# Guarding the prefetch of paired projection weights in a hand-synchronised adaLN attention and FFN kernel

A Trainium2 kernel in raw Bass, reviewed for correctness before it was run.

## The reference

~~~python
import numpy as np
import jax
import jax.numpy as jnp
def _softmax(x, axis=-1):
    return jax.nn.softmax(x, axis=axis)
def _gelu(x):
    return jax.nn.gelu(x, approximate=True)
def _silu(x):
    return jax.nn.silu(x)
def _sigmoid(x):
    return jax.nn.sigmoid(x)
def _layernorm(x, axis=-1, eps=1e-05):
    m = jnp.mean(x, axis=axis, keepdims=True)
    v = jnp.var(x, axis=axis, keepdims=True)
    return (x - m) / jnp.sqrt(v + eps)
def _scatter_add(tgt, idx, src, axis=0):
    return tgt.at[idx].add(src)
def _segment_sum(src, seg, n):
    return jax.ops.segment_sum(src, seg, n)
kernel_name = 'mk_adaln_d1_jaxref_r4_592ea4'
def setup_inputs(seed: int=0):
    np.random.seed(seed)
    _w = jnp.asarray
    def _L0_attn_setup():
        import jax, jax.numpy as jnp
        import numpy as np
        B, S, D = (2, 512, 256)
        H, DH = (16, 64)
        DQL, DKVL = (128, 128)
        DR = 64
        TOPK = 64
        LN_EPS = 1e-05
        ROPE_BASE = 10000.0
        def _rope_tables(seq_len, dim):
            inv_freq = 1.0 / ROPE_BASE ** (np.arange(0, dim, 2, dtype=np.float32) / dim)
            t = np.arange(seq_len, dtype=np.float32)
            freqs = np.outer(t, inv_freq)
            cos = np.concatenate([np.cos(freqs), np.cos(freqs)], -1)[:, ::2]
            sin = np.concatenate([np.sin(freqs), np.sin(freqs)], -1)[:, ::2]
            return (jnp.asarray(cos), jnp.asarray(sin))
        def _apply_rope_subspace(x, d_rope):
            s = x.shape[-2]
            cos, sin = _rope_tables(s, d_rope)
            xr, xp = (x[..., :d_rope], x[..., d_rope:])
            e, o = (xr[..., 0::2], xr[..., 1::2])
            rot = jnp.stack([e * cos - o * sin, e * sin + o * cos], axis=-1).reshape(xr.shape)
            return jnp.concatenate([rot, xp], axis=-1)
        def _reference_tuple_inner(x, w_down_q, w_down_kv, w_up_q, w_up_k, w_up_v, w_out, ln_scale, ln_bias):
            b, s, d = x.shape
            residual = x
            mu = jnp.mean(x, axis=-1, keepdims=True)
            var = jnp.mean((x - mu) ** 2, axis=-1, keepdims=True)
            h = (x - mu) * jax.lax.rsqrt(var + LN_EPS) * ln_scale + ln_bias
            c_q = h @ w_down_q.T
            c_kv = h @ w_down_kv.T
            q = (c_q @ w_up_q.T).reshape(b, s, H, DH).transpose(0, 2, 1, 3)
            k = (c_kv @ w_up_k.T).reshape(b, s, H, DH).transpose(0, 2, 1, 3)
            v = (c_kv @ w_up_v.T).reshape(b, s, H, DH).transpose(0, 2, 1, 3)
            q = _apply_rope_subspace(q, DR)
            k = _apply_rope_subspace(k, DR)
            scale = 1.0 / np.sqrt(DH).astype(np.float32)
            scores = jnp.einsum('bhqd,bhkd->bhqk', q, k) * scale
            _, indices = jax.lax.top_k(scores, min(TOPK, s))
            attn = jax.nn.softmax(scores, axis=-1)
            out = jnp.einsum('bhqk,bhkd->bhqd', attn, v)
            out = out.transpose(0, 2, 1, 3).reshape(b, s, H * DH)
            out = out @ w_out.T + residual
            return (out, indices.astype(jnp.int64))
        key = jax.random.key(seed)
        ks = jax.random.split(key, 7)
        init = lambda k, shape: jax.random.normal(k, shape, jnp.float32) * 0.02
        return {'x': jax.random.normal(ks[0], (B, S, D), jnp.float32), 'w_down_q': init(ks[1], (DQL, D)), 'w_down_kv': init(ks[2], (DKVL, D)), 'w_up_q': init(ks[3], (H * DH, DQL)), 'w_up_k': init(ks[4], (H * DH, DKVL)), 'w_up_v': init(ks[5], (H * DH, DKVL)), 'w_out': init(ks[6], (D, H * DH)), 'ln_scale': jnp.ones((D,), jnp.float32), 'ln_bias': jnp.zeros((D,), jnp.float32)}
    _L0_attn_in = _L0_attn_setup()
    def _L0_ffn_setup():
        import jax, jax.numpy as jnp
        import numpy as np
        LORA_DIM = 16
        LORA_TOKEN_INDEX = 1
        B, S, D, H = (4, 512, 256, 1024)
        key = jax.random.key(seed)
        ks = jax.random.split(key, 6)
        x = jax.random.normal(ks[0], (B, S, D), dtype=jnp.float32)
        W1 = jax.random.normal(ks[1], (H, D), dtype=jnp.float32) * 0.02
        b1 = jnp.zeros((H,), dtype=jnp.float32)
        W2 = jax.random.normal(ks[2], (D, H), dtype=jnp.float32) * 0.02
        b2 = jnp.zeros((D,), dtype=jnp.float32)
        scale = jnp.asarray(0.001, dtype=jnp.float32)
        return {'x': x, 'W1': W1, 'b1': b1, 'W2': W2, 'b2': b2, 'scale': scale}
    _L0_ffn_in = _L0_ffn_setup()
    _L0_c = _w((lambda *s: np.random.randn(*s).astype(np.float32) * 0.05)(8, 256))
    _L0_wmod = _w((lambda *s: np.random.randn(*s).astype(np.float32) * 0.05)(256, 6 * 256) * 256 ** (-0.5))
    _d = {'L0_attn_x': _L0_attn_in['x'], 'L0_attn_w_down_q': _L0_attn_in['w_down_q'], 'L0_attn_w_down_kv': _L0_attn_in['w_down_kv'], 'L0_attn_w_up_q': _L0_attn_in['w_up_q'], 'L0_attn_w_up_k': _L0_attn_in['w_up_k'], 'L0_attn_w_up_v': _L0_attn_in['w_up_v'], 'L0_attn_w_out': _L0_attn_in['w_out'], 'L0_attn_ln_scale': _L0_attn_in['ln_scale'], 'L0_attn_ln_bias': _L0_attn_in['ln_bias'], 'L0_ffn_W1': _L0_ffn_in['W1'], 'L0_ffn_b1': _L0_ffn_in['b1'], 'L0_ffn_W2': _L0_ffn_in['W2'], 'L0_ffn_b2': _L0_ffn_in['b2'], 'L0_ffn_scale': _L0_ffn_in['scale'], 'L0_c': _L0_c, 'L0_wmod': _L0_wmod}
    _x0 = _d['L0_attn_x']
    _d['L0_attn_x'] = jax.random.normal(jax.random.fold_in(jax.random.key(seed), 1), (8, 1024, 256), dtype=_x0.dtype)
    del _x0
    return _d
def reference(L0_attn_x, L0_attn_w_down_q, L0_attn_w_down_kv, L0_attn_w_up_q, L0_attn_w_up_k, L0_attn_w_up_v, L0_attn_w_out, L0_attn_ln_scale, L0_attn_ln_bias, L0_ffn_W1, L0_ffn_b1, L0_ffn_W2, L0_ffn_b2, L0_ffn_scale, L0_c, L0_wmod):
    def _L0_attn_ref(x, w_down_q, w_down_kv, w_up_q, w_up_k, w_up_v, w_out, ln_scale, ln_bias):
        import jax, jax.numpy as jnp
        import numpy as np
        B, S, D = (2, 512, 256)
        H, DH = (16, 64)
        DQL, DKVL = (128, 128)
        DR = 64
        TOPK = 64
        LN_EPS = 1e-05
        ROPE_BASE = 10000.0
        def _rope_tables(seq_len, dim):
            inv_freq = 1.0 / ROPE_BASE ** (np.arange(0, dim, 2, dtype=np.float32) / dim)
            t = np.arange(seq_len, dtype=np.float32)
            freqs = np.outer(t, inv_freq)
            cos = np.concatenate([np.cos(freqs), np.cos(freqs)], -1)[:, ::2]
            sin = np.concatenate([np.sin(freqs), np.sin(freqs)], -1)[:, ::2]
            return (jnp.asarray(cos), jnp.asarray(sin))
        def _apply_rope_subspace(x, d_rope):
            s = x.shape[-2]
            cos, sin = _rope_tables(s, d_rope)
            xr, xp = (x[..., :d_rope], x[..., d_rope:])
            e, o = (xr[..., 0::2], xr[..., 1::2])
            rot = jnp.stack([e * cos - o * sin, e * sin + o * cos], axis=-1).reshape(xr.shape)
            return jnp.concatenate([rot, xp], axis=-1)
        def _reference_tuple_inner(x, w_down_q, w_down_kv, w_up_q, w_up_k, w_up_v, w_out, ln_scale, ln_bias):
            b, s, d = x.shape
            residual = x
            mu = jnp.mean(x, axis=-1, keepdims=True)
            var = jnp.mean((x - mu) ** 2, axis=-1, keepdims=True)
            h = (x - mu) * jax.lax.rsqrt(var + LN_EPS) * ln_scale + ln_bias
            c_q = h @ w_down_q.T
            c_kv = h @ w_down_kv.T
            q = (c_q @ w_up_q.T).reshape(b, s, H, DH).transpose(0, 2, 1, 3)
            k = (c_kv @ w_up_k.T).reshape(b, s, H, DH).transpose(0, 2, 1, 3)
            v = (c_kv @ w_up_v.T).reshape(b, s, H, DH).transpose(0, 2, 1, 3)
            q = _apply_rope_subspace(q, DR)
            k = _apply_rope_subspace(k, DR)
            scale = 1.0 / np.sqrt(DH).astype(np.float32)
            scores = jnp.einsum('bhqd,bhkd->bhqk', q, k) * scale
            _, indices = jax.lax.top_k(scores, min(TOPK, s))
            attn = jax.nn.softmax(scores, axis=-1)
            out = jnp.einsum('bhqk,bhkd->bhqd', attn, v)
            out = out.transpose(0, 2, 1, 3).reshape(b, s, H * DH)
            out = out @ w_out.T + residual
            return (out, indices.astype(jnp.int64))
        return _reference_tuple_inner(x, w_down_q, w_down_kv, w_up_q, w_up_k, w_up_v, w_out, ln_scale, ln_bias)[0]
    def _L0_ffn_ref(x, W1, b1, W2, b2, scale):
        import jax, jax.numpy as jnp
        import numpy as np
        LORA_DIM = 16
        LORA_TOKEN_INDEX = 1
        B, S, D, H = (4, 512, 256, 1024)
        Bx, Sx, Dx = x.shape
        Hx = W1.shape[0]
        lt = jax.lax.dynamic_slice_in_dim(x, LORA_TOKEN_INDEX, LORA_DIM, axis=1)
        even = lt[:, ::2, :]
        odd = lt[:, 1::2, :]
        m1 = (even[:, :4, :, None] * odd[:, :4, None, :]).reshape(Bx, Hx, Dx)
        m2 = (even[:, 4:, :, None] * odd[:, 4:, None, :]).reshape(Bx, Dx, Hx)
        h = jnp.einsum('bsd,hd->bsh', x, W1) + scale * jnp.einsum('bsd,bhd->bsh', x, m1) + b1
        h = jax.nn.gelu(h, approximate=False)
        out = jnp.einsum('bsh,oh->bso', h, W2) + scale * jnp.einsum('bsh,boh->bso', h, m2) + b2
        return out
    x = L0_attn_x
    mod = (_silu(L0_c) @ L0_wmod).reshape(L0_c.shape[0], 6, 1, -1)
    sa, ca, ga, sb, cb, gb = (mod[:, 0], mod[:, 1], mod[:, 2], mod[:, 3], mod[:, 4], mod[:, 5])
    ga = (2 * (ga >= 0) - 1) * jnp.maximum(jnp.abs(ga), 0.25)
    gb = (2 * (gb >= 0) - 1) * jnp.maximum(jnp.abs(gb), 0.25)
    h = _layernorm(x, axis=-1) * (1 + ca) + sa
    x = x + ga * _L0_attn_ref(h, L0_attn_w_down_q, L0_attn_w_down_kv, L0_attn_w_up_q, L0_attn_w_up_k, L0_attn_w_up_v, L0_attn_w_out, L0_attn_ln_scale, L0_attn_ln_bias)
    h = _layernorm(x, axis=-1) * (1 + cb) + sb
    x = x + gb * _L0_ffn_ref(h, L0_ffn_W1, L0_ffn_b1, L0_ffn_W2, L0_ffn_b2, L0_ffn_scale)
    return x
_drawn_inputs = setup_inputs
def setup_inputs(seed=0):
    import zlib
    import numpy as np
    out = dict(_drawn_inputs(seed))
    spreads = {'L0_attn_ln_scale': (1.0, 0.6),
     'L0_attn_ln_bias': (0.0, 0.8),
     'L0_ffn_b1': (0.0, 2.0),
     'L0_ffn_b2': (0.0, 2.0)}
    factors = {'L0_attn_w_down_q': 8.0,
     'L0_attn_w_down_kv': 8.0,
     'L0_attn_w_up_q': 8.0,
     'L0_attn_w_up_k': 8.0,
     'L0_attn_w_up_v': 8.0,
     'L0_attn_w_out': 8.0,
     'L0_ffn_W1': 8.0,
     'L0_ffn_W2': 5.784}
    for name, (base, spread) in spreads.items():
        noise = np.random.default_rng([zlib.crc32(name.encode()), seed]).standard_normal(out[name].shape)
        drawn = base * np.exp(spread * noise) if base else spread * noise
        out[name] = jnp.asarray(drawn.astype(out[name].dtype))
    for name, factor in factors.items():
        out[name] = (out[name] * factor).astype(out[name].dtype)
    return out
~~~

## The kernel before

This version failed with a data race:

~~~text
RaceCondition: Single-core race (core 0)
WRITE(wp0) without proper synchronization with prior op READ(wp0) which is PE instruction #57, but this WRITE is only synchronized with PE instructions through #54. The current op is SDMA packets on HWDGE queue of SP (qSPDynamicHW) engines 0,1,2,3,4,5,6,7,8,9,10,11,12,13,14,15 (#22 on engine 0).
Prior Instruction I-440 :  PE Matmult wait:S[m_used]>=R[PE_tmp_433] out=[dt.float32@M2_set:[[512, 128], [1, 512]]] in=[dt.float32@cT_set+512:[[2048, 128], [1, 512]], dt.float32@wp0_set:[[512, 128], [1, 128]]] start_tensor_calc=True stop_tensor_calc=True tile_size=(128, 128) tile_position=(0, 0)  update:S[m_ready]++1
Current Instruction I-138 :  SP DMACopy out=[dt.float32@wp0_set:[[512, 128], [1, 512]], R64[SP_bcreg0_lo:SP_bcreg0_hi]] in=[dt.float32@in_w_pair_set:R[SP_tmp_136][[512, 128], [1, 512]], R64[SP_bcreg0_lo:SP_bcreg0_hi]] queue=qSPDynamicHW mode=Copy oob_is_err=True cce_op=AluOpType.bypass single_packet=False ant_dge_precooked=True  update:S[wp_in0]+=16
~~~

~~~python
from contextlib import ExitStack
import concourse.bass as bass
from concourse import mybir
B, S, D = 8, 1024, 256
H, DH = 16, 64
R = 128
HID = 1024
P = 128
NP = H // 2
NT = S // P
KD = D // P
NH = HID // P
HALF = 512
NHALF = S // HALF
TPH = HALF // P
LORA = 4
EPS = 1e-5
SCALE = DH ** -0.5
M_RING = 3
M_PROJ, M_SUM, M_MAX, M_ROW = 8, 2, 4 * NT, 2
M_PREP = M_PROJ + M_MAX + M_ROW
M_STEP = M_PREP + M_SUM
M_A = 4 + NT
M_PREP0 = M_A
M_STEP0 = M_PREP0 + M_PREP
M_STEP1 = M_STEP0 + M_PREP
M_LAST = M_STEP1 + (NP - 2) * M_STEP
M_FIN = M_LAST + M_SUM
M_C = M_FIN + M_SUM
M_OUT, M_LORA, M_FFN2 = NT // 2, 4, NT // 2
M_ALL = M_C + M_OUT + M_LORA + M_FFN2
T_RING = 3
T_TR = 4
T_A = T_TR + NT
T_PAIR = 4 * NT
T_C = T_A + NP * T_PAIR
T_ALL = T_C + T_TR + 2 * NH
P_RING = 8
ADDS = 4 * (NT - 1)
PV = 2 * NT
def step_base(p):
    return M_STEP1 + (p - 1) * M_STEP
def build(nc, x, w_pair, w_v, w_down, w_out, w1, w2, ln_cols, b1_cols, b2, lora_scale,
          c_cols, w_mod, rope, ident_in, diag_in, out):
    f32, f32r = mybir.dt.float32, mybir.dt.float32r
    ALU, ACT, AX = mybir.AluOpType, mybir.ActivationFunctionType, mybir.AxisListType
    mod_d = nc.dram_tensor("mod_rows", [B, 6 * D], f32, kind="Internal").ap()
    inv_d = nc.dram_tensor("inverse_sums", [2, S], f32, kind="Internal").ap()
    ctx = ExitStack()
    with ctx:
        def sb(name, shape, dt=f32, stack=ctx):
            return stack.enter_context(nc.sbuf_tensor(name, shape, dt))
        def sem(name):
            return ctx.enter_context(nc.semaphore(name))
        ident = sb("ident", [P, P])
        ones = sb("ones", [P, P])
        diag = sb("diag", [NT, NT])
        neg_half = sb("neg_half", [P, NT])
        ln_t = sb("ln_t", [P, 2 * KD])
        b1_t = sb("b1_t", [P, NH])
        b2_bc = sb("b2_bc", [P, D])
        ls_bc = sb("ls_bc", [P, 1])
        mod_t = sb("mod_t", [P, 2 * KD, B])
        mod_c = sb("mod_c", [P, 2 * KD, 1])
        cos_sin = sb("cos_sin", [P, 2, S])
        wo = sb("wo", [P, NP, D])
        mod_bc = sb("mod_bc", [P, 4, D])
        xres = sb("xres", [P, NT, D])
        cT = sb("cT", [P, 2, S])
        VS = sb("VS", [P, NP, S])
        wp = [sb(f"wp{u}", [P, 4, P]) for u in range(2)]
        sums = sb("sums", [P, S])
        rb = sb("rb", [P, S])
        cs = sb("cs", [P, 2, NT])
        rc = sb("rc", [P, 2, NT])
        stats = sb("stats", [P, NT, 6])
        mv = sb("mv", [P, NT, 2])
        ve = sb("ve", [P, NT])
        rstd = sb("rstd", [P, NT])
        mxp = sb("mxp", [P, 2 * NT, 2])
        mx = sb("mx", [P, 2 * NT])
        sodd = sb("sodd", [P, KD, 2 * LORA])
        T2m = [[sb(f"T2m{u}{h}", [P, S], f32r) for h in range(2)] for u in range(2)]
        T2s = [[sb(f"T2s{u}{h}", [P, S], f32r) for h in range(2)] for u in range(2)]
        def shared(*layouts):
            made = []
            for n, layout in enumerate(layouts):
                stack = ctx if n == len(layouts) - 1 else ExitStack()
                made += [sb(name, shape, dt, stack) for name, shape, dt in layout]
                if n < len(layouts) - 1:
                    stack.close()
            return made
        xt, hbuf, nbuf, hT, hid, *t1 = shared(
            [("xt", [P, NT, D], f32), ("hbuf", [P, NT, D], f32), ("nbuf", [P, NT, D], f32),
             ("hT", [P, KD, S], f32)],
            [("hid", [P, NH, S], f32)],
            [(f"T1{k}{u}{h}", [P, S], f32r) for k in "ms" for u in range(2) for h in range(2)])
        T1m, T1s = [t1[0:2], t1[2:4]], [t1[4:6], t1[6:8]]
        w1_sb, w2_sb, Pt = shared(
            [("w1_sb", [P, KD, HID], f32), ("w2_sb", [P, NH, D], f32)],
            [("Pt", [P, P_RING, HALF], f32)])
        n2buf, D_sb, acc = shared(
            [("n2buf", [P, NT, D], f32), ("D_sb", [P, KD, 2 * LORA, P], f32)],
            [("acc", [P, 2, 2, S], f32)])
        h3T, Vp0, Vp1 = shared([("h3T", [P, KD, S], f32)],
                               [("Vp0", [P, NT, P], f32), ("Vp1", [P, NT, P], f32)])
        Vp = [Vp0, Vp1]
        wd, wv, rot = shared([("wd", [P, KD, 2, R], f32), ("wv", [P, H * DH], f32)],
                             [("rot", [P, 2, S], f32)])
        obuf, tmp = shared([("obuf", [P, 2, 2, D], f32)], [("tmp", [P, 2, HALF], f32)])
        c_sb, e_c, silu_c = (sb(n, [P, KD * B]) for n in ("c_sb", "e_c", "silu_c"))
        wm = VS[:, 0:3, :].rearrange("p a s -> p (a s)").rearrange("p (k n) -> p k n", k=KD)
        modr = VS[0:B, 3:5, :].rearrange("p a s -> p (a s)")[:, 0:6 * D]
        guard = VS[0:B, 5, :].rearrange("p (k d) -> p k d", d=D)
        MB = [ctx.enter_context(nc.psum_tensor(f"M{i}", [P, HALF], f32)) for i in range(M_RING)]
        TB = [ctx.enter_context(nc.psum_tensor(f"T{i}", [P, HALF], f32)) for i in range(T_RING)]
        OB = [ctx.enter_context(nc.psum_tensor(f"O{i}", [P, HALF], f32)) for i in range(2)]
        const_in = sem("const_in")
        const_set = sem("const_set")
        setup = sem("setup")
        exp_c, silu_done = sem("exp_c"), sem("silu_done")
        mod_mm = sem("mod_mm")
        rows_done = sem("rows_done")
        mod_out = sem("mod_out")
        m_ready = sem("m_ready")
        m_used = sem("m_used")
        t_ready = sem("t_ready")
        t_used = sem("t_used")
        rope_done = sem("rope_done")
        hi_done = sem("hi_done")
        lo_done = sem("lo_done")
        max_done = sem("max_done")
        pv_done = sem("pv_done")
        add_done = sem("add_done")
        o_used = sem("o_used")
        inv_done = sem("inv_done")
        norm_done = sem("norm_done")
        x_in = sem("x_in")
        wa_in = sem("wa_in")
        wc_in = sem("wc_in")
        wp_in = [sem(f"wp_in{u}") for u in range(2)]
        v_in = [sem(f"v_in{u}") for u in range(2)]
        cs_in, inv_out, rb_in = sem("cs_in"), sem("inv_out"), sem("rb_in")
        stats_done, merged, var_done = sem("stats_done"), sem("merged"), sem("var_done")
        rstd_done = sem("rstd_done")
        normed = sem("normed")
        modulated = sem("modulated")
        cols_done = sem("cols_done")
        x1_done = sem("x1_done")
        odd_done, spread_done = sem("odd_done"), sem("spread_done")
        gated = sem("gated")
        out_ready = sem("out_ready")
        out_stored = [sem(f"out_stored{i}") for i in range(2)]
        LOADS = 10
        block = ctx.enter_context(nc.Block())
        def steps(eng, b, step):
            step(8 * b, 0, 0, True, False)
            with eng.Fori(0, (NP - 2) // 2) as i:
                for r in (1, 2):
                    step(8 * b + (2 * i + r), 2 * i + r, r % 2, True, True)
            step(8 * b + NP - 1, NP - 1, (NP - 1) % 2, False, True)
        def m_base(b, p):
            if isinstance(p, int) and p == 0:
                return b * M_ALL + M_STEP0
            return b * M_ALL + step_base(p)
        def t_base(b, p):
            return b * T_ALL + T_A + p * T_PAIR
        @block.sync
        def _(sp):
            for dst, src in ((ident[:, :], ident_in), (diag[:, :], diag_in), (ln_t[:, :], ln_cols),
                             (b1_t[:, :], b1_cols), (b2_bc[:, :], b2.partition_broadcast(P)),
                             (ls_bc[:, :], lora_scale.partition_broadcast(P)),
                             (c_sb[:, :], c_cols), (wm, w_mod),
                             (cos_sin[:, :, :], rope), (wo[:, :, :], w_out)):
                sp.dma_start(dst, src).then_inc(const_in, 16)
            sp.wait_ge(rows_done, 3)
            sp.dma_start(mod_d, modr).then_inc(mod_out, 16)
            sp.wait_ge(mod_out, 16)
            def finish(g, m_sums, prev):
                sp.wait_ge(m_used, m_sums)
                for h in range(2):
                    sp.dma_start(cs[:, h, :], sums[64 * h:64 * h + 1, :]).then_inc(cs_in, 16)
                sp.wait_ge(inv_done, g)
                for h in range(2):
                    sp.dma_start(inv_d[h, :].rearrange("(p j) -> p j", p=P), rc[:, h, :]).then_inc(inv_out, 16)
                sp.wait_ge(inv_out, 32 * g)
                for h in range(2):
                    sp.dma_start(rb[64 * h:64 * h + 64, :], inv_d[h:h + 1, :].partition_broadcast(64))\
                        .then_inc(rb_in, 16)
            with sp.Fori(0, B) as b:
                sp.wait_ge(out_ready, 4 * b)
                sp.dma_start(xt[:, :, :], x[bass.ds(b, 1), :, :].rearrange("a (t p) d -> p (a t) d", p=P))\
                    .then_inc(x_in, 16)
                for j, m in enumerate((0, 1, 2, 5)):
                    sp.dma_start(mod_bc[:, j:j + 1, :],
                                 mod_d[bass.ds(b, 1), m * D:(m + 1) * D].partition_broadcast(P))\
                        .then_inc(x_in, 16)
                sp.dma_start(wd[:, :, :, :], w_down).then_inc(wa_in, 16)
                sp.dma_start(wv[:, :], w_v).then_inc(wa_in, 16)
                sp.dma_start(wp[0][:, :, :], w_pair[0]).then_inc(wp_in[0], 16)
                sp.wait_ge(m_used, b * M_ALL + M_A)
                sp.wait_ge(t_used, b * T_ALL + T_A)
                sp.dma_start(Vp[0][:, :, :], VS[:, 0, :]).then_inc(v_in[0], 16)
                def step(g, p, u, prep, fin):
                    if prep:
                        if fin:
                            sp.wait_ge(pv_done, PV * g - PV)
                        sp.dma_start(wp[1 - u][:, :, :], w_pair[bass.ds(p + 1, 1), :, :, :]
                                     .rearrange("a p k n -> p (a k) n")).then_inc(wp_in[1 - u], 16)
                        if fin:
                            sp.wait_ge(pv_done, PV * g)
                        sp.dma_start(Vp[1 - u][:, :, :], VS[:, bass.ds(p + 1, 1), :]).then_inc(v_in[1 - u], 16)
                    if fin:
                        finish(g, m_base(b, p) + (M_PROJ if prep else 0) + M_SUM, p - 1)
                steps(sp, b, step)
                sp.wait_ge(pv_done, PV * 8 * b + PV * NP)
                sp.wait_ge(add_done, ADDS * 8 * b + ADDS * NP)
                sp.dma_start(w1_sb[:, :, :], w1).then_inc(wc_in, 16)
                sp.dma_start(w2_sb[:, :, :], w2).then_inc(wc_in, 16)
                finish(8 * b + NP, b * M_ALL + M_C, NP - 1)
                for w in range(M_FFN2):
                    sp.wait_ge(out_ready, 4 * b + w + 1)
                    sp.dma_start(out[bass.ds(b, 1), 2 * w * P:2 * (w + 1) * P, :]
                                 .rearrange("a (t p) d -> p (a t) d", p=P), obuf[:, w % 2, :, :])\
                        .then_inc(out_stored[w % 2], 16)
            for i in range(2):
                sp.wait_ge(out_stored[i], 16 * B * M_FFN2 // 2)
        @block.tensor
        def _(pe):
            pe.wait_ge(const_in, 16 * LOADS)
            pe.wait_ge(silu_done, 1)
            for n in range(3):
                for k in range(KD):
                    mm = pe.matmul(MB[n][0:B, :], silu_c[:, k * B:(k + 1) * B],
                                   wm[:, k, n * HALF:(n + 1) * HALF], start=(k == 0), stop=(k == KD - 1))
            for j in range(2 * KD):
                for k in range(KD):
                    mm = pe.matmul(TB[0][:, j * B:(j + 1) * B], wm[:, k, 3 * D + j * P:3 * D + (j + 1) * P],
                                   silu_c[:, k * B:(k + 1) * B], start=(k == 0), stop=(k == KD - 1))
            mm.then_inc(mod_mm, 1)
            pe.wait_ge(const_set, 14)
            pe.wait_ge(rows_done, 3)
            with pe.Fori(0, B) as b:
                def m_bank(base, j):
                    pe.wait_ge(m_used, base if j < M_RING else base + (j - M_RING + 1))
                    return MB[j % M_RING]
                def t_bank(base, j):
                    pe.wait_ge(t_used, base if j < T_RING else base + (j - T_RING + 1))
                    return TB[j % T_RING]
                def transposes(base, j, src):
                    k, half = j // NHALF, j % NHALF
                    bank = t_bank(base, j)
                    for c in range(TPH):
                        mm = pe.transpose(bank[:, c * P:(c + 1) * P],
                                          src[:, TPH * half + c, k * P:(k + 1) * P], ident[:, :])
                    mm.then_inc(t_ready, 1)
                ma, ta = b * M_ALL, b * T_ALL
                pe.wait_ge(normed, 3 * NT * b + 2 * NT)
                for j in range(T_TR):
                    transposes(ta, j, nbuf)
                pe.wait_ge(wa_in, 32 * b + 32)
                pe.wait_ge(t_used, ta + T_TR)
                for j in range(4):
                    kind, half = j // 2, j % 2
                    bank = m_bank(ma, j)
                    for k in range(KD):
                        mm = pe.matmul(bank[:, :], wd[:, k, kind, :], hT[:, k, half * HALF:(half + 1) * HALF],
                                       start=(k == 0), stop=(k == KD - 1))
                    mm.then_inc(m_ready, 1)
                pe.wait_ge(m_used, ma + 4)
                for t in range(NT):
                    for f in range(2):
                        bank = m_bank(ma, 4 + t) if f == 0 else t_bank(ta, T_TR + t)
                        pe.matmul(bank[:, :], cT[:, 1, t * P:(t + 1) * P], wv[:, f * HALF:(f + 1) * HALF],
                                  start=True, stop=True).then_inc(m_ready if f == 0 else t_ready, 1)
                def proj(base, j, g, u):
                    if j == 0:
                        pe.wait_ge(wp_in[u], 8 * (g - u) + 16)
                    kind, half, swap = j // 4, j // 2 % 2, j % 2
                    pe.matmul(m_bank(base, j)[:, :], wp[u][:, 2 * kind + swap, :],
                              cT[:, kind, half * HALF:(half + 1) * HALF],
                              start=True, stop=True).then_inc(m_ready, 1)
                def scores_max(base, j, n, g, u):
                    if n == 0:
                        pe.wait_ge(hi_done, 8 * g + 8)
                        pe.wait_ge(lo_done, 4 * g + 2)
                    h, t, half = n // (2 * NT), n // 2 % NT, n % 2
                    pe.matmul(m_bank(base, j)[:, :], T1m[u][h][:, t * P:(t + 1) * P],
                              T1s[u][h][:, half * HALF:(half + 1) * HALF],
                              start=True, stop=True).then_inc(m_ready, 1)
                def max_rows(base, j, h, g):
                    pe.wait_ge(max_done, g + 1)
                    pe.transpose(m_bank(base, j)[0:NT, 0:P], mx[:, h * NT:(h + 1) * NT], ident[:, :])\
                        .then_inc(m_ready, 1)
                def sum_rows(base, j, half, g, u):
                    pe.wait_ge(add_done, ADDS * g + ADDS)
                    bank = m_bank(base, j)
                    for h in range(2):
                        mm = pe.matmul(bank[64 * h:64 * h + 64, :], ones[:, 0:64],
                                       acc[:, u, h, half * HALF:(half + 1) * HALF], start=True, stop=True)
                    mm.then_inc(m_ready, 1)
                base = b * M_ALL + M_PREP0
                for j in range(M_PROJ):
                    proj(base, j, 8 * b, 0)
                for n in range(M_MAX):
                    scores_max(base, M_PROJ + n, n, 8 * b, 0)
                for h in range(2):
                    max_rows(base, M_PROJ + M_MAX + h, h, 8 * b)
                def step(g, p, u, prep, fin):
                    mb, tb = m_base(b, p), t_base(b, p)
                    work = []
                    if prep:
                        work += [(2 + n // 2, proj, (mb, n, g + 1, 1 - u)) for n in range(M_PROJ)]
                    n0 = M_PROJ if prep else 0
                    if fin:
                        work += [(6, sum_rows, (mb, n0 + n, n, g - 1, 1 - u)) for n in range(M_SUM)]
                        n0 += M_SUM
                    if prep:
                        work += [(8 + n // 4, scores_max, (mb, n0 + n, n, g + 1, 1 - u)) for n in range(M_MAX)]
                    def values(i):
                        half, k = i // NT, i % NT
                        pe.wait_ge(t_used, tb + 2 * i + 2)
                        if k == 0 and fin:
                            pe.wait_ge(o_used, 2 * g - 1 + half)
                        for h in range(2):
                            mm = pe.matmul(OB[half][64 * h:64 * h + 64, :], Vp[u][:, k, 64 * h:64 * h + 64],
                                           Pt[:, (2 * i + h) % P_RING, :], start=(k == 0), stop=(k == NT - 1))
                        mm.then_inc(pv_done, 1)
                    pe.wait_ge(lo_done, 4 * g + 4)
                    pe.wait_ge(v_in[u], 8 * (g - u) + 16)
                    for i in range(2 * NT):
                        half, k = i // NT, i % NT
                        for h in range(2):
                            if i == 0:
                                pe.wait_ge(m_used, mb - 1 + h)
                            bank = t_bank(tb, 2 * i + h)
                            q = slice(half * HALF, (half + 1) * HALF)
                            kk = slice(k * P, (k + 1) * P)
                            pe.matmul(bank[:, :], T1s[u][h][:, kk], T1m[u][h][:, q], start=True, stop=False)
                            pe.matmul(bank[:, :], T2s[u][h][:, kk], T2m[u][h][:, q], start=False, stop=True)\
                                .then_inc(t_ready, 1)
                        if i:
                            values(i - 1)
                        for at, what, args in work:
                            if at == i:
                                what(*args)
                    values(2 * NT - 1)
                    if prep:
                        for h in range(2):
                            max_rows(mb, n0 + M_MAX + h, h, g + 1)
                steps(pe, b, step)
                for n in range(M_SUM):
                    sum_rows(b * M_ALL + M_FIN, n, n, 8 * b + NP - 1, (NP - 1) % 2)
                mc, tc = b * M_ALL + M_C, b * T_ALL + T_C
                pe.wait_ge(norm_done, 8 * b + NP)
                for w in range(M_OUT):
                    bank = m_bank(mc, w)
                    for t in range(2):
                        for f in range(NP):
                            mm = pe.matmul(bank[:, t * D:(t + 1) * D], VS[:, f, (2 * w + t) * P:(2 * w + t + 1) * P],
                                           wo[:, f, :], start=(f == 0), stop=(f == NP - 1))
                    mm.then_inc(m_ready, 1)
                pe.wait_ge(normed, 3 * NT * b + 3 * NT)
                for j in range(T_TR):
                    transposes(tc, j, n2buf)
                for j in range(M_LORA):
                    k, g = j // 2, j % 2
                    pe.wait_ge(spread_done, KD * b + k + 1)
                    pe.matmul(m_bank(mc, M_OUT + j)[:, :], ones[:, :], D_sb[:, k, LORA * g:LORA * (g + 1), :],
                              start=True, stop=True).then_inc(m_ready, 1)
                pe.wait_ge(m_used, mc + M_OUT + M_LORA)
                for j in range(2 * NH):
                    half, f = j // NH, j % NH
                    bank = t_bank(tc, T_TR + j)
                    for k in range(KD):
                        mm = pe.matmul(bank[:, :], w1_sb[:, k, f * P:(f + 1) * P],
                                       h3T[:, k, half * HALF:(half + 1) * HALF],
                                       start=(k == 0), stop=(k == KD - 1))
                    mm.then_inc(t_ready, 1)
                for w in range(M_FFN2):
                    pe.wait_ge(t_used, tc + T_TR + NH * (w // 2 + 1))
                    bank = m_bank(mc, M_OUT + M_LORA + w)
                    for t in range(2):
                        for f in range(NH):
                            mm = pe.matmul(bank[:, t * D:(t + 1) * D], hid[:, f, (2 * w + t) * P:(2 * w + t + 1) * P],
                                           w2_sb[:, f, :], start=(f == 0), stop=(f == NH - 1))
                    mm.then_inc(m_ready, 1)
        @block.scalar
        def _(act):
            act.wait_ge(const_in, 16 * LOADS)
            act.activation(e_c[:, :], c_sb[:, :], ACT.Exp, scale=-1.0).then_inc(exp_c, 1)
            with act.Fori(0, B) as b:
                def empty(base, j):
                    act.wait_ge(t_ready, base + j + 1)
                    return TB[j % T_RING]
                ta = b * T_ALL
                for j in range(T_TR):
                    k, half = j // NHALF, j % NHALF
                    act.activation(hT[:, k, half * HALF:(half + 1) * HALF], empty(ta, j)[:, :], ACT.Identity,
                                   bias=ln_t[:, KD + k:KD + k + 1], scale=ln_t[:, k:k + 1]).then_inc(t_used, 1)
                for t in range(NT):
                    act.activation(VS[:, NP // 2:NP, t * P:(t + 1) * P],
                                   empty(ta, T_TR + t)[:, :].rearrange("p (f n) -> p f n", n=P),
                                   ACT.Copy).then_inc(t_used, 1)
                def high(n, g, u):
                    if n % 4 == 0:
                        act.wait_ge(rope_done, 4 * g + 2 + 2 * (n // 4))
                    h = n % 2 if n < 4 else n // 2 % 2
                    src = rot[64 * h:64 * h + 64, n // 4, :]
                    if n < 4:
                        dst = T1m[u][h][0:64, :] if n < 2 else T2m[u][h][64:128, :]
                    else:
                        dst = T1s[u][h][0:64, :] if n % 2 == 0 else T1s[u][h][64:128, :]
                    act.activation(dst, src, ACT.Copy).then_inc(hi_done, 1)
                for n in range(8):
                    high(n, 8 * b, 0)
                def output(half, g, p):
                    act.wait_ge(pv_done, PV * g + NT * (half + 1))
                    act.activation(VS[:, bass.ds(p, 1), half * HALF:(half + 1) * HALF],
                                   OB[half][:, :].rearrange("p (a n) -> p a n", a=1), ACT.Copy).then_inc(o_used, 1)
                def step(g, p, u, prep, fin):
                    tb = t_base(b, p)
                    for j in range(T_PAIR):
                        half, k, h = j // (2 * NT), j // 2 % NT, j % 2
                        bank = empty(tb, j)
                        if fin or j >= P_RING:
                            act.wait_ge(pv_done, PV * g + (j - P_RING) // 2 + 1)
                            i = (j - P_RING) // 2
                            ih, ik = i // NT, i % NT
                            act.wait_ge(add_done, ADDS * g + 2 * (NT - 1) * ih + 2 * max(ik - 1, 0) + h + 1)
                        act.activation(Pt[:, j % P_RING, :], bank[:, :], ACT.Exp, scale=SCALE).then_inc(t_used, 1)
                        if fin and j == 3:
                            output(1, g - 1, p - 1)
                        if j == 19:
                            output(0, g, p)
                        if prep and 12 <= j < 20:
                            high(j - 12, g + 1, 1 - u)
                steps(act, b, step)
                output(1, 8 * b + NP - 1, NP - 1)
                tc = b * T_ALL + T_C
                for j in range(T_TR):
                    k, half = j // NHALF, j % NHALF
                    if j == 0:
                        act.wait_ge(cols_done, b + 1)
                    act.activation(h3T[:, k, half * HALF:(half + 1) * HALF], empty(tc, j)[:, :], ACT.Identity,
                                   bias=mod_c[:, k, :], scale=mod_c[:, KD + k, :]).then_inc(t_used, 1)
                for j in range(2 * NH):
                    half, f = j // NH, j % NH
                    act.activation(hid[:, f, half * HALF:(half + 1) * HALF], empty(tc, T_TR + j)[:, :], ACT.Gelu,
                                   bias=b1_t[:, f:f + 1]).then_inc(t_used, 1)
        @block.gpsimd
        def _(pool):
            pool.memset(ones[:, :], 1.0).then_inc(const_set, 1)
            pool.memset(neg_half[:, :], -0.5).then_inc(const_set, 1)
            for u in range(2):
                for h in range(2):
                    pool.memset(T2m[u][h][0:64, :].bitcast(f32), 0.0).then_inc(const_set, 1)
                    pool.memset(T2s[u][h][0:64, :].bitcast(f32), 0.0).then_inc(const_set, 1)
            pool.wait_ge(const_set, 10)
            for u in range(2):
                for h in range(2):
                    pool.memset(T2s[u][h][0:NT, :].bitcast(f32), 1.0).then_inc(const_set, 1)
            with pool.Fori(0, B) as b:
                def inverse_root(n):
                    pool.wait_ge(var_done, 3 * b + n + 1)
                    pool.tensor_tensor(rstd[:, :], ve[:, :], neg_half[:, :], ALU.pow).then_inc(rstd_done, 1)
                inverse_root(0)
                inverse_root(1)
                def step(g, p, u, prep, fin):
                    tb = t_base(b, p)
                    for i in range(2 * NT):
                        half, k = i // NT, i % NT
                        for h in range(2):
                            if k == 0:
                                continue
                            n = 2 * (NT - 1) * half + 2 * (k - 1) + h
                            j = 2 * i + h
                            pool.wait_ge(t_used, tb + j + 1)
                            if k > 1:
                                pool.wait_ge(add_done, ADDS * g + n - 1)
                            sl = acc[:, u, h, half * HALF:(half + 1) * HALF]
                            pool.tensor_tensor(sl, Pt[:, (j - 2) % P_RING, :] if k == 1 else sl,
                                               Pt[:, j % P_RING, :], ALU.add).then_inc(add_done, 1)
                steps(pool, b, step)
                inverse_root(2)
        @block.vector
        def _(dve):
            dve.wait_ge(const_in, 16 * LOADS)
            dve.wait_ge(exp_c, 1)
            dve.tensor_scalar(e_c[:, :], e_c[:, :], 1.0, None, ALU.add).then_inc(setup, 1)
            dve.wait_ge(setup, 1)
            dve.reciprocal(silu_c[:, :], e_c[:, :]).then_inc(setup, 1)
            dve.wait_ge(setup, 2)
            dve.tensor_tensor(silu_c[:, :], silu_c[:, :], c_sb[:, :], ALU.mult).then_inc(silu_done, 1)
            dve.wait_ge(mod_mm, 1)
            for n in range(3):
                dve.tensor_copy(modr[:, n * HALF:(n + 1) * HALF], MB[n][0:B, :]).then_inc(setup, 1)
            dve.tensor_copy(mod_t[:, 0:KD, :],
                            TB[0][:, 0:KD * B].rearrange("p (k b) -> p k b", b=B)).then_inc(setup, 1)
            dve.tensor_scalar(mod_t[:, KD:2 * KD, :],
                              TB[0][:, KD * B:2 * KD * B].rearrange("p (k b) -> p k b", b=B),
                              1.0, None, ALU.add).then_inc(setup, 1)
            dve.wait_ge(setup, 7)
            ca = modr[:, D:2 * D]
            dve.tensor_scalar(ca, ca, 1.0, None, ALU.add).then_inc(rows_done, 1)
            for n, m in enumerate((2, 5)):
                row, sign, size = modr[:, m * D:(m + 1) * D], guard[:, 2 * n, :], guard[:, 2 * n + 1, :]
                dve.tensor_scalar(size, row, -1.0, None, ALU.mult).then_inc(setup, 1)
                dve.tensor_scalar(sign, row, 0.0, 2.0, ALU.is_ge, ALU.mult).then_inc(setup, 1)
                dve.wait_ge(setup, 9 + 4 * n)
                dve.tensor_tensor(size, size, row, ALU.max).then_inc(setup, 1)
                dve.tensor_scalar(sign, sign, -1.0, None, ALU.add).then_inc(setup, 1)
                dve.wait_ge(setup, 11 + 4 * n)
                dve.scalar_tensor_tensor(out=row, in0=size, scalar=0.25, in1=sign, op0=ALU.max,
                                         op1=ALU.mult).then_inc(rows_done, 1)
            with dve.Fori(0, B) as b:
                def layer_norm(n, src, dst):
                    ln = 3 * b + n
                    for t in range(NT):
                        dve.bn_stats(stats[:, t, :], src[:, t, :]).then_inc(stats_done, 1)
                    dve.wait_ge(stats_done, NT * ln + NT)
                    me, qe, mo, qo = (stats[:, :, i] for i in (1, 2, 4, 5))
                    dve.tensor_tensor(mv[:, :, 0], me, mo, ALU.add).then_inc(merged, 1)
                    dve.tensor_tensor(mv[:, :, 1], me, mo, ALU.subtract).then_inc(merged, 1)
                    dve.tensor_tensor(ve[:, :], qe, qo, ALU.add).then_inc(merged, 1)
                    dve.wait_ge(merged, 6 * ln + 3)
                    dve.tensor_scalar(mv[:, :, 0], mv[:, :, 0], 0.5, None, ALU.mult).then_inc(merged, 1)
                    dve.scalar_tensor_tensor(out=mv[:, :, 1], in0=mv[:, :, 1], scalar=0.25, in1=mv[:, :, 1],
                                             op0=ALU.mult, op1=ALU.mult).then_inc(merged, 1)
                    dve.tensor_scalar(ve[:, :], ve[:, :], 1.0 / D, EPS, ALU.mult, ALU.add).then_inc(merged, 1)
                    dve.wait_ge(merged, 6 * ln + 6)
                    dve.tensor_tensor(ve[:, :], ve[:, :], mv[:, :, 1], ALU.add).then_inc(var_done, 1)
                    dve.wait_ge(rstd_done, ln + 1)
                    for t in range(NT):
                        dve.tensor_scalar(dst[:, t, :], src[:, t, :], mv[:, t, 0:1], rstd[:, t:t + 1],
                                          ALU.subtract, ALU.mult).then_inc(normed, 1)
                def row(j, n=NT):
                    return mod_bc[:, j:j + 1, :].broadcast_to([P, n, D])
                dve.wait_ge(x_in, 80 * b + 80)
                layer_norm(0, xt, hbuf)
                dve.wait_ge(normed, 24 * b + 8)
                dve.tensor_tensor(hbuf[:, :, :], hbuf[:, :, :], row(1), ALU.mult).then_inc(modulated, 1)
                dve.wait_ge(modulated, 4 * b + 1)
                dve.tensor_tensor(hbuf[:, :, :], hbuf[:, :, :], row(0), ALU.add).then_inc(modulated, 1)
                dve.wait_ge(modulated, 4 * b + 2)
                layer_norm(1, hbuf, nbuf)
                dve.wait_ge(normed, 24 * b + 16)
                dve.tensor_tensor(hbuf[:, :, :], hbuf[:, :, :], row(2), ALU.mult).then_inc(modulated, 1)
                dve.wait_ge(modulated, 4 * b + 3)
                dve.tensor_tensor(xres[:, :, :], xt[:, :, :], hbuf[:, :, :], ALU.add).then_inc(modulated, 1)
                def filled(base, j):
                    dve.wait_ge(m_ready, base + j + 1)
                    return MB[j % M_RING]
                ma = b * M_ALL
                for j in range(4):
                    kind, half = j // 2, j % 2
                    dve.tensor_copy(cT[:, kind, half * HALF:(half + 1) * HALF], filled(ma, j)[:, :])\
                        .then_inc(m_used, 1)
                for t in range(NT):
                    dve.tensor_copy(VS[:, 0:NP // 2, t * P:(t + 1) * P],
                                    filled(ma, 4 + t)[:, :].rearrange("p (f n) -> p f n", n=P))\
                        .then_inc(m_used, 1)
                for i in range(2):
                    dve.wait_ge(out_stored[i], 32 * b)
                def rotate(base, g):
                    dve.wait_ge(hi_done, 8 * g)
                    for j in range(M_PROJ):
                        kind, half, swap = j // 4, j // 2 % 2, j % 2
                        sl = slice(half * HALF, (half + 1) * HALF)
                        dst = tmp[:, half, :] if swap else rot[:, kind, sl]
                        dve.tensor_tensor(dst, filled(base, j)[:, :], cos_sin[:, swap, sl], ALU.mult)\
                            .then_inc(m_used, 1)
                        if swap:
                            dve.wait_ge(m_used, base + j + 1)
                            dve.tensor_tensor(rot[:, kind, sl], rot[:, kind, sl], tmp[:, half, :], ALU.add)\
                                .then_inc(rope_done, 1)
                def low(n, g, u):
                    h, kind = n % 2, n // 2
                    dve.wait_ge(hi_done, 8 * g + (1, 4, 5, 8)[n])
                    rows = slice(64 * h, 64 * h + 64)
                    high = (T1m[u][0], T2m[u][1], T1s[u][0], T1s[u][1])[n][rows, :]
                    dst = (T1m if kind == 0 else T2s)[u][h][64:128, :]
                    dve.tensor_tensor(dst, rot[rows, kind, :], high.bitcast(f32), ALU.subtract)\
                        .then_inc(lo_done, 1)
                def maxima(base, j, n):
                    dve.tensor_reduce(mxp[:, n // 2, n % 2:n % 2 + 1], filled(base, j)[:, :], AX.X, ALU.max)\
                        .then_inc(m_used, 1)
                def rows_of_maxima(base, j, g, u):
                    dve.wait_ge(m_used, base + j)
                    dve.tensor_reduce(mx[:, :], mxp[:, :, :], AX.X, ALU.max).then_inc(max_done, 1)
                    for h in range(2):
                        bank = filled(base, j + h)
                        dve.tensor_tensor(T2m[u][h][0:NT, :].rearrange("t (a n) -> t a n", n=P),
                                          bank[0:NT, 0:P].rearrange("t (a n) -> t a n", a=1)
                                          .broadcast_to([NT, NT, P]),
                                          diag[:, :].rearrange("t (a n) -> t a n", n=1)
                                          .broadcast_to([NT, NT, P]), ALU.mult).then_inc(m_used, 1)
                def take_sums(base, j):
                    for half in range(NHALF):
                        dve.tensor_copy(sums[:, half * HALF:(half + 1) * HALF], filled(base, j + half)[:, :])\
                            .then_inc(m_used, 1)
                def invert(g):
                    dve.wait_ge(cs_in, 32 * g)
                    dve.reciprocal(rc[:, :, :], cs[:, :, :]).then_inc(inv_done, 1)
                def normalise(g, p):
                    dve.wait_ge(rb_in, 32 * g)
                    dve.wait_ge(o_used, 2 * g)
                    sl = VS[:, bass.ds(p, 1), :]
                    dve.tensor_tensor(sl, sl, rb[:, :].rearrange("p (a n) -> p a n", a=1), ALU.mult)\
                        .then_inc(norm_done, 1)
                base = ma + M_PREP0
                rotate(base, 8 * b)
                for n in range(4):
                    low(n, 8 * b, 0)
                for n in range(M_MAX):
                    maxima(base, M_PROJ + n, n)
                rows_of_maxima(base, M_PROJ + M_MAX, 8 * b, 0)
                def step(g, p, u, prep, fin):
                    mb = m_base(b, p)
                    j = 0
                    if prep:
                        rotate(mb, g + 1)
                        j += M_PROJ
                    if fin:
                        take_sums(mb, j)
                        j += M_SUM
                    if prep:
                        for n in range(4):
                            low(n, g + 1, 1 - u)
                        for n in range(M_MAX):
                            maxima(mb, j + n, n)
                            if fin and n == 7:
                                invert(g)
                            if fin and n == 23:
                                normalise(g, p - 1)
                        rows_of_maxima(mb, j + M_MAX, g + 1, 1 - u)
                    elif fin:
                        invert(g)
                        normalise(g, p - 1)
                steps(dve, b, step)
                take_sums(ma + M_FIN, 0)
                invert(8 * b + NP)
                normalise(8 * b + NP, NP - 1)
                mc, tc = ma + M_C, b * T_ALL + T_C
                dve.tensor_copy(mod_c[:, :, :], mod_t[:, :, bass.ds(b, 1)]).then_inc(cols_done, 1)
                for w in range(M_OUT):
                    bank = filled(mc, w)
                    dve.tensor_tensor(obuf[:, w % 2, :, :], bank[:, :].rearrange("p (t d) -> p t d", d=D),
                                      row(2, 2), ALU.mult).then_inc(m_used, 1)
                    dve.wait_ge(m_used, mc + w + 1)
                    sl = xres[:, 2 * w:2 * w + 2, :]
                    dve.tensor_tensor(sl, sl, obuf[:, w % 2, :, :], ALU.add).then_inc(x1_done, 1)
                dve.wait_ge(x1_done, M_OUT * b + M_OUT)
                layer_norm(2, xres, n2buf)
                dve.wait_ge(t_used, tc + T_TR)
                dve.tensor_scalar(sodd[:, :, :], h3T[:, :, 2:2 + 4 * LORA:2], ls_bc[:, 0:1], None, ALU.mult)\
                    .then_inc(odd_done, 1)
                for k in range(KD):
                    dve.tensor_tensor(D_sb[:, k, :, :],
                                      ident[:, :].rearrange("p (a n) -> p a n", a=1)
                                      .broadcast_to([P, 2 * LORA, P]),
                                      h3T[:, k, 1:1 + 4 * LORA:2].rearrange("p (a n) -> p a n", n=1)
                                      .broadcast_to([P, 2 * LORA, P]), ALU.mult).then_inc(spread_done, 1)
                dve.wait_ge(odd_done, b + 1)
                dve.wait_ge(wc_in, 32 * b + 32)
                for j in range(M_LORA):
                    k, second = j // 2, j % 2
                    bank = filled(mc, M_OUT + j)
                    for i in range(LORA):
                        even = bank[:, i * P:(i + 1) * P]
                        for s in range(KD):
                            if second:
                                dst = w2_sb[:, s:NH:KD, 64 * i + 32 * k:64 * i + 32 * k + 32]
                                src = even.rearrange("p (a c) -> p c a", c=4)
                            else:
                                dst = w1_sb[:, s, D * i + P * k:D * i + P * (k + 1)]
                                src = even
                            last = dve.scalar_tensor_tensor(
                                out=dst, in0=src, scalar=sodd[:, s, LORA * second + i:LORA * second + i + 1],
                                in1=dst, op0=ALU.mult, op1=ALU.add)
                    last.then_inc(m_used, 1)
                for w in range(M_FFN2):
                    if w >= 2:
                        dve.wait_ge(out_stored[w % 2], 32 * b + 16 * (w // 2))
                    bank = filled(mc, M_OUT + M_LORA + w)
                    o = obuf[:, w % 2, :, :]
                    dve.tensor_tensor(o, bank[:, :].rearrange("p (t d) -> p t d", d=D),
                                      b2_bc[:, :].rearrange("p (a d) -> p a d", a=1).broadcast_to([P, 2, D]),
                                      ALU.add).then_inc(m_used, 1)
                    dve.wait_ge(m_used, mc + M_OUT + M_LORA + w + 1)
                    dve.tensor_tensor(o, o, row(3, 2), ALU.mult).then_inc(gated, 1)
                    dve.wait_ge(gated, M_FFN2 * b + w + 1)
                    dve.tensor_tensor(o, o, xres[:, 2 * w:2 * w + 2, :], ALU.add).then_inc(out_ready, 1)
def kernel(**inputs):
    import numpy as np
    import concourse.bacc as bacc
    from concourse.bass_utils import run_bass_kernel_spmd
    a = {n.removeprefix("L0_"): np.asarray(v) for n, v in inputs.items()}
    inv_freq = 1.0 / 10000.0 ** (np.arange(0, DH, 2, dtype=np.float32) / DH)
    freqs = np.outer(np.arange(S, dtype=np.float32), inv_freq)
    cos = np.concatenate([np.cos(freqs), np.cos(freqs)], -1)[:, ::2].T
    sin = np.concatenate([np.sin(freqs), np.sin(freqs)], -1)[:, ::2].T
    signed = np.stack([-sin, sin], 1)
    rope = np.stack([np.tile(np.repeat(cos, 2, 0), (2, 1)),
                     np.tile(signed.reshape(DH, S), (2, 1))], 1).astype(np.float32)
    def pairs(w):
        return w.reshape(NP, P, R).transpose(0, 2, 1)
    def swapped(w):
        return w.reshape(-1, 2, R)[:, ::-1, :].reshape(w.shape)
    def tiles(w):
        return w.reshape(-1, P, w.shape[1]).transpose(1, 0, 2)
    wq, wk = a["attn_w_up_q"], a["attn_w_up_k"]
    arrays = {
        "x": a["attn_x"],
        "w_pair": np.stack([pairs(wq), pairs(swapped(wq)), pairs(wk), pairs(swapped(wk))], 2),
        "w_v": a["attn_w_up_v"].T,
        "w_down": np.stack([tiles(a["attn_w_down_q"].T), tiles(a["attn_w_down_kv"].T)], 2),
        "w_out": tiles(a["attn_w_out"].T),
        "w1": tiles(a["ffn_W1"].T),
        "w2": tiles(a["ffn_W2"].T),
        "ln_cols": np.concatenate([a["attn_ln_scale"].reshape(KD, P), a["attn_ln_bias"].reshape(KD, P)]).T,
        "b1_cols": a["ffn_b1"].reshape(NH, P).T,
        "b2": a["ffn_b2"].reshape(1, D),
        "lora_scale": a["ffn_scale"].reshape(1, 1),
        "c_cols": tiles(a["c"].T).reshape(P, KD * B),
        "w_mod": tiles(a["wmod"]),
        "rope": rope,
        "ident_in": np.eye(P, dtype=np.float32),
        "diag_in": -np.eye(NT, dtype=np.float32),
    }
    nc = bacc.Bacc("TRN2", target_bir_lowering=False, num_devices=1)
    args, sent = {}, {}
    for name, v in arrays.items():
        v = np.ascontiguousarray(v)
        sent[f"in_{name}"] = v
        args[name] = nc.dram_tensor(f"in_{name}", v.shape, mybir.dt.from_np(v.dtype), kind="ExternalInput").ap()
    args["out"] = nc.dram_tensor("out_0", (B, S, D), mybir.dt.float32, kind="ExternalOutput").ap()
    build(nc, **args)
    return run_bass_kernel_spmd(nc, [sent], core_ids=[0]).results[0]["out_0"]
~~~

## The change

The sync queue prefetches the next head pair's up-projection weights into a two-slot buffer while the current pair is in attention. The wait before that load is raised by one count of `pv_done`, so the load also follows the first value matmul of the preceding step. TensorE runs in order, so this places the batch's opening projections, which read slot 0, before the overwrite. The rest of the per-pair pipeline across the five engines is unchanged.

~~~diff
--- before.py
+++ after.py
@@ -203,9 +203,9 @@
                 sp.dma_start(Vp[0][:, :, :], VS[:, 0, :]).then_inc(v_in[0], 16)
                 def step(g, p, u, prep, fin):
                     if prep:
                         if fin:
-                            sp.wait_ge(pv_done, PV * g - PV)
+                            sp.wait_ge(pv_done, PV * g - PV + 1)
                         sp.dma_start(wp[1 - u][:, :, :], w_pair[bass.ds(p + 1, 1), :, :, :]
                                      .rearrange("a p k n -> p (a k) n")).then_inc(wp_in[1 - u], 16)
                         if fin:
                             sp.wait_ge(pv_done, PV * g)
~~~

## The check

The check is the build for the chip, then a run in the instruction-level simulator with its race detector on. The run must end, and the outputs must be finite and agree with the reference within bounds. The ways it can end:

A. it passes
B. a data race: two accesses to the same memory (SBUF, PSUM or DRAM) that nothing orders, a PSUM bank conflict among them
C. a semaphore race: a wait that different increments can meet, or an increment or clear that is not ordered with a wait and can change what the wait sees
D. deadlock or hang: instructions wait on each other for ever, whether the build finds the cycle, the simulator stops, or the run times out
E. NaN or inf turns up in an output or on the way
F. wrong values: finite, but they differ from the reference by more than the check allows
G. a read of memory that was never written or still holds another tile's data, or an access out of bounds
H. the build refuses the kernel: no space, an operand or instruction that the hardware rules do not allow, or a check of the builder such as low-precision accumulation
I. the chip stops the program with an error

## The review, before the run

**The changed wait.** The reported race was the p=1 load of `wp[0]`, with g=1. The old `PV * g - PV` is 0 there, so nothing held the load behind the opening `proj` matmuls.
- With `+ 1` the load waits for `values(0)` of step 0. TensorE issues that after all eight opening projections, so the race is closed.
- For b≥1 the target at p=1 is 128b+1, which the same argument covers.
- For p≥2 the slot was last read in step p-2, and the count covers that whole step.
- `values(0)` of step 0 needs nothing that SP issues later, so the new wait adds no cycle.
- `wp_in[u]` at `8 * (g - u) + 16` matches one load per pair of that parity, 64 per batch.

**Other buffers checked.**
- `Vp[1-u]` waits for `PV * g`, after its last reader. Its source in `VS` is covered by `M_A` and `T_A`.
- `Pt` ring of 8: reuse waits on `pv_done` and `add_done`. For p≥1 and j<8, the negative indices give ADDS·g−7+h at j=0 and 1, which is the right add of the previous step.
- Counts: M sections are 12, 42, 42, 6×44, 2, 2, 12 = 376. T sections are 12, 256, 20 = 288. Both agree between producer and consumer.
- PSUM: 3+3+2 banks. Each new section waits for the previous one to drain.
- Aliases: `rot` over `wd`/`wv` is ordered by `m_ready`, `T1m[0]` over `xt` by `rope_done`, and `tmp` over `obuf` by `out_stored`.
- `T2m`/`T2s` rows 0:64 are set before use (`const_set` 14).
- Numerics: the high/low split, the diagonal of negated maxima and the rope signs agree with the reference.

The old race fired while TensorE was still at its third opening projection (`#57`). That run therefore says nothing about the steady pipeline, which has to be traced afresh.

**Least trusted: the high halves against `scores_max`, inside one step.** TensorE schedules `(8 + n // 4, scores_max, (mb, n0 + n, n, g + 1, 1 - u))`, so n=0 comes at i=8. Its first act is `pe.wait_ge(hi_done, 8 * g + 8)` with g+1 passed in. It needs all eight `high` copies of the next pair.

ScalarE issues those copies under `if prep and 12 <= j < 20: high(j - 12, g + 1, 1 - u)`, each after the exponential of tile j. `high(6)` follows the exponential of j=18, and `high(7)` that of j=19. Each exponential first waits in `empty(tb, j)` for `t_ready` ≥ tb+j+1.

Tile j is produced by TensorE at i=j//2, so tiles 18 and 19 come at i=9. Step 0 of batch 0 goes as follows:
- Opening preparation leaves `hi_done` = 8.
- At i=8 TensorE issues score tiles 16 and 17, runs `values(7)`, then blocks until `hi_done` ≥ 16.
- ScalarE finishes j=16 with `high(4)` and j=17 with `high(5)`, so `hi_done` = 14.
- ScalarE then waits for `t_ready` ≥ tb+19, which only TensorE at i=9 can give.

TensorE is in program order and never reaches i=9. ScalarE is in program order too, so it cannot hoist `high(6)` above the exponential of j=18. VectorE also stops, in `low(3)`, which needs `hi_done` 16. SP stops at `pv_done` ≥ 16, with the count at 8.

Three score banks do not help, because the score matmuls of i=9 stand behind the blocked instruction. No other engine increments `hi_done` or `t_ready`. The cycle does not depend on timing. It would need the copies finished by j=17, or `scores_max` started at i=10 or later.

**Could something fail earlier?** Up to i=8 of step 0, the projections, rope, maxima, exponentials, adds and weight loads all have an ordering wait. No earlier fault was found.

Chances: A 3%, B 4%, C 1%, D 89%, E 0.5%, F 1%, G 0.5%, H 0.5%, I 0.5%.

Forecast: D

## The result

The version deadlocked.

~~~text
DeadlockException: Deadlock detected!
simulate(): machine quiescent with 7 timeline(s) still parked — deadlock:
  core 0 I-2659: parked on SemWait { wait: SyncWait { sync_type: semaphore, id: 110, ant_name: Some("t_ready"), wait_mode: sem_ge_reg, wait_value: None, wait_reg: Some("Activation_tmp_2655") }, receive_overhead_ns: 4 }
  core 0 I-3962: parked on SemWait { wait: SyncWait { sync_type: semaphore, id: 111, ant_name: Some("t_used"), wait_mode: sem_ge_reg, wait_value: None, wait_reg: Some("Pool_tmp_3959") }, receive_overhead_ns: 35 }
  core 0 I-3964: parked on DeviceAcquire { device: Engine { engine: Pool, component: WAIT_STAGE }, role: OTHER, parts: DeviceParts { mask: 65535, mode: 0 } }
  core 0 I-5101: parked on SemWait { wait: SyncWait { sync_type: semaphore, id: 113, ant_name: Some("hi_done"), wait_mode: sem_ge_reg, wait_value: None, wait_reg: Some("DVE_tmp_5098") }, receive_overhead_ns: 7 }
  core 0 I-5103: parked on DeviceAcquire { device: Engine { engine: DVE, component: WAIT_STAGE }, role: OTHER, parts: DeviceParts { mask: 65535, mode: 0 } }
  core 0 I-5942: parked on SemWait { wait: SyncWait { sync_type: semaphore, id: 116, ant_name: Some("pv_done"), wait_mode: sem_ge_reg, wait_value: None, wait_reg: Some("SP_tmp_127") }, receive_overhead_ns: 0 }
  core 0 I-5959: parked on SemWait { wait: SyncWait { sync_type: semaphore, id: 113, ant_name: Some("hi_done"), wait_mode: sem_ge_reg, wait_value: None, wait_reg: Some("PE_tmp_760") }, receive_overhead_ns: 12 }
  Core 0: ACT waits for PE, PE waits for ACT.
  The program has branches, so an instruction said to be still to come may never run.
  Core 0: ACT is stuck at I-2659 (RegisterAlu, just before kernel.py:431): t_ready (Sem110) is 30 and must be >= 31. PE I-321 (Matmult, kernel.py:254) adds 1 on each pass of its loop, and PE is stuck in that loop at I-5959; 159 more instructions would add to it.
  Core 0: PE is stuck at I-5959 (FusedRegOps, just before kernel.py:288): hi_done (Sem113) is 14 and must be >= 16. ACT I-2506 (Activation, kernel.py:414) adds 1 on each pass of its loop, and ACT is stuck in that loop at I-2659; 31 more instructions would add to it.
  Core 0: PL is stuck at I-3962 (TensorTensor, kernel.py:482): t_used (Sem111) is 30 and must be >= 31. ACT I-2454 (Activation, kernel.py:399) adds 1 on each pass of its loop, and ACT is stuck in that loop at I-2659; 159 more instructions would add to it.
[cut]
~~~

## The repair

A later version passed the same check. Against the failing version:

~~~diff
--- before.py
+++ after.py
@@ -433,8 +433,8 @@
                             output(1, g - 1, p - 1)
                         if j == 19:
                             output(0, g, p)
-                        if prep and 12 <= j < 20:
-                            high(j - 12, g + 1, 1 - u)
+                        if prep and 10 <= j < 18:
+                            high(j - 10, g + 1, 1 - u)
                 steps(act, b, step)
                 output(1, 8 * b + NP - 1, NP - 1)
                 tc = b * T_ALL + T_C
~~~

## Why

**The fault.** Two in-order engines meet in one attention step with a wait placed too early. The lines are in the scalar block, `if prep and 12 <= j < 20:` with `high(j - 12, g + 1, 1 - u)`, and in the tensor block, `pe.wait_ge(hi_done, 8 * g + 8)`. That wait is scheduled by `work += [(8 + n // 4, scores_max, (mb, n0 + n, n, g + 1, 1 - u)) for n in range(M_MAX)]`.

**TensorE order in a step with prep.** At i=8 it issues score tiles 16 and 17 and runs `values(7)`. The work due at 8 comes next, beginning with `scores_max` n=0 and its wait. Tiles 18 and 19 come after that, at i=9.

**ScalarE order.** It waits for tile 18 in `empty(tb, j)`, runs that exponential, then runs `high(6)`. It then waits for tile 19, runs that exponential, then runs `high(7)`.

So TensorE waits for eight copies whose last two stand behind tiles 18 and 19, and ScalarE waits for tile 18, which stands behind TensorE's wait.

**The numbers fit step 0 of batch 0.**
- `hi_done`: the opening preparation gives 8. Copies 0 to 5 follow j=12 to 17, making 14. TensorE passes g+1 = 1, so it needs 8·1+8 = 16. The tool says "hi_done (Sem113) is 14 and must be >= 16".
- `t_ready`: tb = T_A = 4+8 = 12. Eighteen tiles make 30. ScalarE needs 12+18+1 = 31. The tool says "t_ready (Sem110) is 30 and must be >= 31".
- `t_used`: ScalarE has emptied all 18 tiles, so it stands at 30. The pool engine wants tb+18+1 = 31 for its first add of the second half, which takes tiles 16 and 18.

The other engines are bystanders. VectorE is parked on `hi_done`, which fits `low(3)` with its target of 16. SP is parked on `pv_done`, which fits `PV * g` = 16 against a count of 8. The part of the output shown prints no values for these two.

**The change under review did not cause this.** The `+ 1` only delays a weight load, and its target of 1 had been met by `values(0)`. The PE and ACT lines of the cycle are the same in the version before. That run stopped earlier, at a race with PE instruction #57: 14 setup matmuls, 16 transposes, 8 down projections and 16 value projections make 54, and the third opening projection is #57. It never reached the cycle. That the old version would also have hung is read from the code, not run.

**The repair.** `if prep and 10 <= j < 18:` with `high(j - 10, g + 1, 1 - u)` puts `high(7)` behind the exponential of j=17. Tiles 16 and 17 are issued before the wait, so `hi_done` can reach 16.

The copies are not too early for their inputs. `high(0)` at j=10 needs the query rope, whose projections are issued at i=2 and 3. `high(4)` at j=14 needs the key rope, projected at i=4 and 5, while tile 14 itself comes at i=7. This removes the cycle rather than hiding it, and the version with this one change passed. The `+ 1` stays in that version.

**Not settled.** No run shows whether another placement, or a split wait inside `scores_max`, would also work.

## On a chip

Yes: it would hang, because both waits are real semaphore waits in the kernel and every instruction that could still raise either count stands behind one of the two waits. The Trainium skill's "PSUM — Partial Sum Buffer" says that ScalarE's queue is strict FIFO and that TensorE's matmuls start in program order, so neither engine could step round its wait; a run on a chip is not shown.

## The review in hindsight

The deciding step was to place the eighth copy against the tile it follows: "`high(6)` follows the exponential of j=18, and `high(7)` that of j=19", set beside "Tile j is produced by TensorE at i=j//2, so tiles 18 and 19 come at i=9". From there the review gave `hi_done` = 14 and a wait for tb+19, which is 31 here; the tool printed both values. It also helped to note that the old run had ended at the third opening projection, so it was no evidence for the steps after it.

One real flaw lies in the remark on cures: "or `scores_max` started at i=10 or later". The start is one trip too late as a bound, since work at i=9 comes after tiles 18 and 19 are issued. It also skips a count: 32 matmuls at four per trip fill i=8 to 15 exactly, and `for i in range(2 * NT)` ends at 15. A later start with `n // 4` would leave entries that never match `at == i`, so it would need denser packing as well. Its other suggestion, copies finished by j=17, is what the repair does.

## What to carry to other kernels

When two in-order engines exchange semaphores both ways inside a software-pipelined step, list each engine's instructions in program order and check that no increment a wait needs depends, directly or through another engine, on work the waiting engine issues after that wait. Do this with the exact slot numbers: here a window two tiles too late closed the cycle. A run ended by a race report says nothing about the schedule after that point, so after fixing one, trace the part of the schedule that had not yet run.
